# A change to a kernel

A Trainium2 kernel in raw Bass. Each change is traced through the code before it is run; then its result is given, and at the end why.

## The kernel

This version passes the check below. Parts that the changes do not touch are left out, as marked.

~~~python
from contextlib import ExitStack
import concourse.bass as bass
from concourse import mybir
F32 = mybir.dt.float32
F32R = mybir.dt.float32r
U32 = mybir.dt.uint32
ALU = mybir.AluOpType
ACT = mybir.ActivationFunctionType
AX = mybir.AxisListType
B, C, HH = 32, 256, 14
HW = HH * HH
IMGS = 2
CH = IMGS * HW
T = B // IMGS
SUB = 98
NSUB = CH // SUB
PADW = 16
PADHW = PADW * PADW
WID = 64
KC = 16
E0 = 32
NH, NE, HD, HID = 8, 16, 32, 128
NEG = -3.0e38
EPS_LN_C, EPS_LN_T, EPS_BN = 1e-6, 1e-5, 1e-5
SLOTS = 10
# ... lines 26 to 44 stand in the diff
    return slice(t * size, (t + 1) * size) if isinstance(t, int) else bass.ds(t * size, size)
def build(nc, x, c1T, c2T, c3T, invts, lut1, lut2, lut3, bn1, bn2, bn3, routerT, w_moe,
          se_w1T, se_b1, se_w2T, se_b2, se_wgT, se_bg, wm, bm, emb, w1, b1, w2, b2, wo, bo, out):
    with ExitStack() as ctx:
        def sb(name, shape, dt=F32):
            return ctx.enter_context(nc.sbuf_tensor(name, shape, dt))
# ... lines 51 to 63 left out
        V = sb("V", [128, 2, T, CH])
        BIG = sb("BIG", [128, E0 * 2 * C])
        OUT = BIG[:, 0:2 * T * CH].rearrange("p (h t c) -> p h t c", h=2, t=T)
        YS = sb("YS", [128, T, 2, IMGS])
        xs = sb("xs", [128, 2, 2, CH])
        vv = sb("vv", [128, 2, 2, CH])
        vr = sb("vr", [128, 2, CH], F32R)
        sq = sb("sq", [128, 2, CH])
        rs = sb("rs", [128, CH])
        nm = sb("nm", [SUB, NSUB, 64])
        nmT = sb("nmT", [64, 2, CH], F32R)
# ... lines 75 to 80 stand in the diff
        bnb = sb("bnb", [128, 2])
        bnt = sb("bnt", [128, 2])
        gb1 = sb("gb1", [64, 2])
        gb2 = sb("gb2", [64, 2])
        gb3 = sb("gb3", [128, 2, 2])
        inv = sb("inv", [128, 3])
        inv2 = sb("inv2", [128, 3])
        mean_w = sb("mean_w", [128, 128])
# ... lines 89 to 95 stand in the diff
        eps_t = sb("eps_t", [128, 1])
        psM = ctx.enter_context(nc.psum_tensor("psM", [128, 512], F32))
        psN = ctx.enter_context(nc.psum_tensor("psN", [128, 2, 512], F32))
        psS = ctx.enter_context(nc.psum_tensor("psS", [128, 2, 512], F32))
        psZ = ctx.enter_context(nc.psum_tensor("psZ", [128, 2, 512], F32))
        psO = ctx.enter_context(nc.psum_tensor("psO", [128, 512], F32))
        ypad_d = nc.dram_tensor("ypad_d", [WID, B * PADHW + 64], F32)
        x_v = x.rearrange("(t b) (h p) w -> t p h b w", b=IMGS, h=2)
        out_v = out.rearrange("(t b) (h p) w -> t p h b w", b=IMGS, h=2)
        s_const = sem("s_const")
        s_go = sem("s_go")
        def wait_alone(eng, s, value):
            if isinstance(value, int):
                wait(eng, s, value)
            else:
                count = eng.snap(eng.to_reg(value))
                eng.wait_ge(s_go, 1)
                eng.wait_ge(s, count)
        def dma_x(eng, t, n, u, free, need, landed):
            wait(eng, free, need)
            for h in range(2):
                src = x_v[t:t + 1] if isinstance(t, int) else x_v[bass.ds(t, 1)]
                eng.dma_start(xs[:, u, h].rearrange("p (b w) -> p b w", b=IMGS),
                              src[0, :, h]).then_inc(landed[u], 16)
        s_set = sem("s_set")
        s_iota = sem("s_iota")
        with nc.Block() as block:
            @block.sync
            def _(eng):
                eng.dma_start(inv[:], invts.partition_broadcast(128)).then_inc(s_const, 16)
# ... lines 126 to 129 left out
            @block.gpsimd
            def _(eng):
                eng.memset(mean_w[:], 1.0 / C)
                eng.memset(ones_c[:], 1.0)
# ... lines 134 to 163 stand in the diff
        class Norm:
            def __init__(self, name, eps):
                self.eps = eps
                self.mean, self.dev, self.sqr, self.var, self.log, self.rstd, self.done = (
                    sem(f"{name}_{x}") for x in ("mean", "dev", "sqr", "var", "log", "rstd", "done"))
            def pe_mean(self, eng, t, src):
                for h in range(2):
                    m = eng.matmul(psM[:, 0:CH], mean_w[:], src[:, h], start=(h == 0), stop=(h == 1))
                m.then_inc(self.mean, 1)
            def dve_dev(self, eng, t, src, dst):
                wait(eng, self.mean, t + 1)
                eng.tensor_tensor(dst, src, psM[:, 0:CH].unsqueeze(1).to_broadcast([128, 2, CH]),
# ... lines 176 to 179 left out
            def pe_var(self, eng, t):
                wait(eng, self.sqr, t + 1)
                for h in range(2):
                    m = eng.matmul(psM[:, 0:CH], mean_w[:], sq[:, h], start=(h == 0), stop=(h == 1))
                m.then_inc(self.var, 1)
            def act_rstd(self, eng, t):
                wait(eng, self.var, t + 1)
                wait(eng, self.done, t)
                eng.activation(rs[:], psM[:, 0:CH], ACT.Ln, bias=self.eps[:, 0:1]).then_inc(self.log, 1)
                wait(eng, self.log, t + 1)
                eng.activation(rs[:], rs[:], ACT.Exp, scale=-0.5).then_inc(self.rstd, 1)
# ... lines 191 to 197 stand in the diff
                    return c2.enter_context(nc.sbuf_tensor(f"{name}_{n}", shape, dt))
                cen = sb2("cen", [KP, blocks, KC])
                per = cols // blocks // KC
                wb = sb2("wb", [KP, blocks, per, KC])
                cb = sb2("cb", [KP, blocks, per, KC])
                wb_r = sb2("wb_r", [KP, blocks, per * KC], F32R)
# ... lines 204 to 213 stand in the diff
                with nc.Block() as block:
                    @block.sync
                    def _(eng):
                        eng.dma_start(cen[:], cT).then_inc(S["cen"], 16)
                        eng.dma_start(lut_s[:], lut.rearrange("(j p) o -> p j o", p=128)).then_inc(S["cen"], 16)
                        if "setup_dma" in prep:
                            prep["setup_dma"](eng, env)
                        eng.wait_ge(S["cen"], 32)
                    @block.vector
                    def _(eng):
                        if "setup_dve" in prep:
                            prep["setup_dve"](eng, env)
                        eng.memset(nmT[:].bitcast(F32), 0.0)
                        eng.wait_ge(S["cen"], 32)
# ... lines 228 to 233 left out
                        eng.tensor_scalar(cb[:], cb[:], inv[0:KP, which:which + 1], None, ALU.mult).then_inc(S["w"], 1)
# ... lines 235 to 237 left out
                        eng.wait_ge(S["bias"], 1)
                        eng.tensor_copy(bias_t[:], psO[:, 0:J]).then_inc(S["bias"], 1)
                    @block.gpsimd
                    def _(eng):
                        eng.wait_ge(S["w"], 2)
                        for w_ in (wb, cb):
                            for b in range(blocks):
                                m = eng.affine_select(out=w_[:, b], in_=w_[:, b], compare_op=ALU.is_ge, fill=0.0,
                                                      base=0, pattern=[[-extent, per], [0, KC]],
                                                      channel_multiplier=1)
                        m.then_inc(S["w"], 1)
                        eng.wait_ge(S["w"], 3)
                        for w_ in (wb, cb):
                            for b in range(blocks):
                                m = eng.affine_select(out=w_[:, b], in_=w_[:, b], compare_op=ALU.is_ge, fill=0.0,
                                                      base=extent - 1, pattern=[[extent, per], [0, KC]],
                                                      channel_multiplier=-1)
                        m.then_inc(S["w"], 1)
                    @block.tensor
                    def _(eng):
# ... lines 258 to 260 left out
                        for j in range(J):
                            m = eng.matmul(psO[:, j:j + 1], cbf[:, j * per_tile:(j + 1) * per_tile],
                                           ones_c[0:KP, :], start=True, stop=True)
                        m.then_inc(S["bias"], 1)
                    @block.scalar
# ... lines 266 to 298 stand in the diff
                                for dst, src, b, lo, hi in n_scores(env, u, s):
                                    K = src.shape[0]
                                    eng.matmul(dst, src, wb_r[0:K, b, lo:hi], start=True, stop=False)
# ... lines 302 to 310 stand in the diff
                                m.then_inc(S["tr"], 1)
                        def back(k, t, n, u):
                            if k < J:
                                g = t * J + k
                                if k == 0:
                                    wait_alone(eng, S["nmt"], t + 1)
                                wait_alone(eng, S["exp"], g - 1)
                                w_, src = t_scores(env, wb, k, u)
# ... lines 319 to 385 stand in the diff
                @block.vector
                def _(eng):
                    for h in range(halves):
                        m = eng.bn_aggr(aggr[0:P, h], stats[0:P, h].rearrange("p t k -> p (t k)"))
                    m.then_inc(s, 1)
                    eng.wait_ge(s, 3)
                    g = gb[0:P].unsqueeze(1) if halves == 1 else gb[:]
                    eng.tensor_tensor(bns[0:P, 0:halves], bnt[0:P, 0:halves], g[:, :, 0], ALU.mult).then_inc(s, 1)
                    eng.wait_ge(s, 4)
                    eng.tensor_tensor(bnt[0:P, 0:halves], aggr[0:P, 0:halves, 0], bns[0:P, 0:halves],
                                      ALU.mult).then_inc(s, 1)
# ... lines 397 to 399 left out
                def _(eng):
                    eng.wait_ge(s, 1)
                    eng.activation(bnt[0:P, 0:halves], aggr[0:P, 0:halves, 1], ACT.Ln,
                                   bias=eps_t[0:P, 0:1]).then_inc(s, 1)
                    eng.wait_ge(s, 2)
                    eng.activation(bnt[0:P, 0:halves], bnt[0:P, 0:halves], ACT.Exp, scale=-0.5).then_inc(s, 1)
        def a_sync(eng, env, k, t, n, u):
# ... lines 407 to 437 stand in the diff
        def a_t(env, wb, j, u):
            q = 32 * (j % 4)
# ... lines 440 to 446 stand in the diff
            with nc.Block() as block:
                @block.vector
                def _(eng):
                    eng.memset(ypad[:], 0.0).then_inc(s_pad0, 1)
                @block.scalar
                def _(eng):
                    eng.wait_ge(s_pad0, 1)
                    for t in range(T):
                        src = OUT[0:WID, 0, t].rearrange("p (b r w) -> p b r w", b=IMGS, r=HH)
                        for b in range(IMGS):
                            m = eng.activation(ypad[:, t * IMGS + b, 1:1 + HH, 1:1 + HH], src[:, b], ACT.Relu,
                                               bias=bnb[0:WID, 0:1], scale=bns[0:WID, 0:1])
                    m.then_inc(s_pad, 1)
                @block.sync
                def _(eng):
                    eng.wait_ge(s_pad, 1)
                    flat = ypad[:].rearrange("p b r w -> p (b r w)")
                    eng.dma_start(ypad_d.ap()[:, 0:B * PADHW], flat).then_inc(s_padst, 16)
                    eng.dma_start(ypad_d.ap()[:, B * PADHW:], flat[:, 0:64]).then_inc(s_padst, 16)
                    eng.wait_ge(s_padst, 32)
        def b_memory(sb2):
            size = 8 * IMGS * HH * PADW
            free = BIG[0:72, 2 * T * CH:2 * T * CH + size].rearrange("p (g c) -> p g c", g=8)
# ... lines 470 to 476 stand in the diff
                    src = ypad_d.ap()[:, off:off + B * PADHW].rearrange("(g c) (t b r) -> t c g b r", g=8, b=IMGS, r=PADHW)
                    src = (src[t:t + 1] if isinstance(t, int) else src[bass.ds(t, 1)])[0]
                    for b in range(IMGS):
                        eng.dma_start(pat[u][tap:tap + 64:9, :, b * HH * PADW:(b + 1) * HH * PADW],
                                      src[:, :, b, 0:HH * PADW]).then_inc(env["ld"][u], 16)
        def b_pool(eng, env, k, t, n, u):
            if k == 1:
                wait_alone(eng, env["ld"][u], (n + 1) * 16 * 9 * IMGS)
                wait_alone(eng, env["S"]["nsc"], t * NSUB)
                src = env["mem"]["pat"][u].rearrange("p g (r w) -> p g r w", w=PADW)[:, :, :, 0:HH]
                dst = env["mem"]["pat_r"][:].rearrange("p g (r w) -> p g r w", w=HH)
                eng.tensor_copy(dst, src).then_inc(env["S"]["src"], 1)
        def b_n(env, u, s):
            flat = psN[0:SUB].rearrange("p a b -> p (a b)")
            for g in range(8):
                v = env["mem"]["pat_r"][:, g, s * SUB:(s + 1) * SUB]
                yield (flat[:, g * 128:(g + 1) * 128], v, g, 0, 128)
        def b_t(env, wb, j, u):
            v = env["mem"]["pat"][u][:, j].rearrange("p (r w) -> p r w", w=PADW)[:, :, 0:HH]
            return wb[:, j].rearrange("p a k -> p (a k)"), v
        amm("b", 8, 72, 64, WID, 1, c2T, lut2, 8, 9, b_n, b_t,
            dict(memory=b_memory, sync=b_sync, pool=b_pool), 1)
        bn_coefs("b", 1, WID, gb2)
        def c_memory(sb2):
# ... lines 501 to 507 stand in the diff
        def c_pool(eng, env, k, t, n, u):
            if k == 1:
                wait_alone(eng, env["S"]["relu"], t + 1)
                wait_alone(eng, env["S"]["nsc"], t * NSUB)
                eng.tensor_copy(env["mem"]["y_r"][:], env["mem"]["y"][:, u]).then_inc(env["S"]["src"], 1)
        def c_n(env, u, s):
            yield (psN[0:SUB, 0, 0:256], env["mem"]["y_r"][:, s * SUB:(s + 1) * SUB], 0, 0, 256)
        def c_t(env, wb, j, u):
            w_ = wb[:].rearrange("p b a k -> p (b a k)")[32 * j:32 * j + 32, j * 128:(j + 1) * 128]
            return w_, env["mem"]["y"][32 * j:32 * j + 32, u]
        amm("c", 2, 64, 16, C, 2, c3T.rearrange("p (b k) -> p b k", b=1), lut3, 1, 4, c_n, c_t,
            dict(memory=c_memory, act=c_act, pool=c_pool), 0)
        bn_coefs("c", 2, 128, gb3)
        NT = T * NSUB
# ... lines 522 to 525 left out
        xn_d = nc.dram_tensor("xn_d", [NT * SUB, C], F32)
# ... lines 527 to 529 left out
        def sbd(name, shape, dt=F32):
            return d_ctx.enter_context(nc.sbuf_tensor(name, shape, dt))
        w_moe_s = BIG
        router_s = sbd("router_s", [128, 2, E0])
        before = sbd("before", [SUB, SUB])
# ... lines 535 to 548 left out
        D = {k: sem(f"d_{k}") for k in ("w", "set", "pre", "relu", "x1", "vst", "tr", "ev", "lgd", "rt", "exp",
# ... lines 550 to 552 left out
        with nc.Block() as block:
# ... lines 554 to 558 left out
            def _(eng):
                eng.memset(ones_s[:], 1.0)
                eng.memset(before[:], 1.0).then_inc(D["set"], 1)
                eng.iota(iota_i[:, 0:E0], pattern=[[-1, E0]], base=E0, channel_multiplier=0).then_inc(D["set"], 1)
                eng.wait_ge(D["set"], 2)
                eng.affine_select(out=before[:], in_=before[:], compare_op=ALU.is_ge, fill=0.0, base=-1,
                                  pattern=[[1, SUB]], channel_multiplier=-1)
# ... lines 566 to 569 left out
        with nc.Block() as block:
            @block.sync
            def _(eng):
                def front(k, t, n, u):
                    if k == 0:
                        wait(eng, D["vst"], t - 1)
                        dma_x(eng, t, n, u, dn.dev, t - 1, d_ld)
                def back(k, t, n, u):
                    if k == 4:
                        wait(eng, D["ev"], t * NSUB + NSUB)
                        dst = xn_d.ap().rearrange("(t s p) c -> t p s c", p=SUB, s=NSUB)[at_chunk(t)][0]
                        eng.dma_start(dst, xnb[:, u]).then_inc(d_xst[u], 16)
                staged(eng, front, back)
                for u in range(2):
                    eng.wait_ge(d_xst[u], T // 2 * 16)
            @block.vector
            def _(eng):
                def front(k, t, n, u):
                    ts = at_chunk(t)
# ... lines 589 to 594 left out
                    if k == 1:
                        wait(eng, d_ld[u], (n + 1) * 32)
                        wait(eng, D["relu"], t + 1)
                        eng.tensor_tensor(xs[:, u], xs[:, u], vv[:, u], ALU.add).then_inc(D["x1"], 1)
                    if k == 2:
                        dn.dve_dev(eng, t, xs[:, u], vv[:, u])
                    if k == 7:
                        dn.dve_norm(eng, t, vv[:, u], vv[:, u]).then_inc(dn.done, 1)
                def back(k, t, n, u):
                    if k not in (4, 5, 6):
                        return
                    count = [{4: 0, 5: 13, 6: 15}[k]]
                    def step(ins):
                        ins.then_inc(D["rt"], 1)
                        count[0] += 1
                        wait_alone(eng, D["rt"], t * RT + count[0])
# ... lines 611 to 613 left out
                    if k == 4:
                        wait(eng, D["lgd"], t + 1)
                        step(eng.tensor_copy(L(LG), psN[0:SUB, 0, 0:NSUB * E0].rearrange("p (s e) -> p s e", s=NSUB)))
                        src = LG
                        for j, mask in ((0, M1), (1, M2)):
# ... lines 619 to 624 left out
                            if j == 0:
# ... lines 626 to 629 left out
                                src = LG2
                        eng.tensor_tensor(L(M2), L(EQ), many(3), ALU.is_equal).then_inc(D["rt"], 1)
                        assert count[0] == 11
                    if k == 5:
                        wait_alone(eng, D["rt"], t * RT + 12)
                        eng.tensor_tensor(L(MASK), L(M1), L(M2), ALU.add).then_inc(D["rt"], 1)
                        wait_alone(eng, D["exp"], t + 1)
# ... lines 637 to 654 left out
            def _(eng):
                def front(k, t, n, u):
                    if k == 0:
# ... lines 658 to 660 left out
                        m.then_inc(D["relu"], 1)
# ... lines 662 to 666 left out
                def back(k, t, n, u):
                    if k < NSUB:
                        wait(eng, D["tr"], t * NSUB + k + 1)
                        if k == 0:
                            wait(eng, d_xst[u], n * 16)
                        eng.activation(xnb[:, u, k], psS[0:SUB, k % 2, 0:C], ACT.Copy).then_inc(D["ev"], 1)
                    if k == 4:
                        wait(eng, D["rt"], t * RT + 12)
                        eng.activation(lg[:, EX], lg[:, DL], ACT.Exp).then_inc(D["exp"], 1)
# ... lines 676 to 678 left out
                def front(k, t, n, u):
                    if k == 1:
                        wait_alone(eng, D["x1"], t + 1)
                        eng.tensor_copy(V[:, :, at_chunk(t)].rearrange("p h t c -> p h (t c)"),
                                        xs[:, u]).then_inc(D["vst"], 1)
                staged(eng, front, nothing)
            @block.tensor
            def _(eng):
                def front(k, t, n, u):
                    if k == 1:
                        wait(eng, D["x1"], t + 1)
                        wait(eng, dn.log, t)
                        dn.pe_mean(eng, t, xs[:, u])
                    if k == 2:
                        dn.pe_var(eng, t)
                def back(k, t, n, u):
# ... lines 695 to 709 left out
                    if k == 5:
                        wait_alone(eng, D["rt"], t * RT + 13)
                        for s in range(NSUB):
                            dst = psN[0:SUB, 1, s * E0:(s + 1) * E0]
# ... lines 714 to 721 left out
        with nc.Block() as block:
# ... lines 723 to 730 left out
            def _(eng):
                count = [0]
                def step(ins):
                    ins.then_inc(D["mid"], 1)
                    count[0] += 1
                    eng.wait_ge(D["mid"], count[0])
                cnt, tl, base, ends = (flat[0:SUB, 32 * i:32 * i + 32] for i in range(4))
# ... lines 738 to 776 left out
        with nc.Block() as block:
# ... lines 778 to 780 left out
                def front(k, t, n, u):
                    if k == 0:
                        wait_alone(eng, g_sc[u], n * 16 * NSUB * 2)
                        eng.tensor_copy(idx[:, u], SLOT[:, at_chunk(t)].rearrange("p t s j -> p (t s j)")).then_inc(G["ix"], 1)
                staged(eng, front, nothing, slots=1)
            @block.sync
            def _(eng):
# ... lines 788 to 791 left out
                def front(k, t, n, u):
                    if k == 0:
                        wait(eng, g_sc[u], n * 16 * NSUB * 2)
                        src = xn_d.ap().rearrange("(t s p) c -> t p s c", p=SUB, s=NSUB)[at_chunk(t)][0]
                        eng.dma_start(xnb[:, u], src).then_inc(g_ld[u], 16)
# ... lines 797 to 805 left out
                def front(k, t, n, u):
                    if k == 0:
                        wait_alone(eng, G["ix"], t + 1)
                        wait_alone(eng, g_ld[u], (n + 1) * 16)
                        for s in range(NSUB):
                            for j in range(2):
                                eng.indirect_dma_start(
                                    xg_d.ap(), bass.IndirectOffsetOnAxis(ap=idx[:, u, 2 * s + j:2 * s + j + 1], axis=0),
                                    xnb[:, u, s], None).then_inc(g_sc[u], 16)
# ... lines 815 to 817 left out
        X = {k: sem(f"x_{k}") for k in ("tr", "ev", "mm", "y")}
# ... lines 819 to 826 left out
                def front(k, t, n, u):
                    wait(eng, X["tr"], t - 1)
                    eng.dma_start(xr[:, u], xg_d.ap()[at_chunk(t, ROWS)]).then_inc(x_ld[u], 16)
# ... lines 830 to 832 left out
                def front(k, t, n, u):
                    wait_alone(eng, x_ld[u], (n + 1) * 16)
                    wait_alone(eng, X["ev"], t - 1)
                    for h in range(2):
                        m = eng.transpose(psS[:, u, h * 128:(h + 1) * 128], xr[:, u, h * 128:(h + 1) * 128], ident[:])
                    m.then_inc(X["tr"], 1)
                def back(k, t, n, u):
                    e = eng.value_load(EID[0:1, at_chunk(t)], min_val=0, max_val=E0 - 1)
                    wait(eng, X["ev"], t + 1)
                    wait(eng, X["y"], t - 1)
                    for h in range(2):
                        m = eng.matmul(psZ[:, u, 0:C], xt[:, u, h * 128:(h + 1) * 128],
                                       w_moe_s[:, bass.ds(e * (2 * C) + h * C, C)], start=(h == 0), stop=(h == 1))
                    m.then_inc(X["mm"], 1)
# ... lines 847 to 849 left out
                def front(k, t, n, u):
                    wait(eng, X["tr"], t + 1)
                    wait(eng, X["mm"], t - 1)
                    eng.activation(xt[:, u], psS[:, u, 0:C], ACT.Copy).then_inc(X["ev"], 1)
# ... lines 854 to 856 left out
                def back(k, t, n, u):
                    wait(eng, X["mm"], t + 1)
                    wait(eng, x_st[u], n * 16)
                    eng.tensor_copy(yr[:, u], psZ[:, u, 0:C]).then_inc(X["y"], 1)
# ... lines 861 to 863 left out
                def back(k, t, n, u):
                    wait(eng, X["y"], t + 1)
                    eng.dma_start(yg_d.ap()[at_chunk(t, ROWS)], yr[:, u]).then_inc(x_st[u], 16)
# ... lines 867 to 886 left out
                def back(k, t, n, u):
                    if k == 2:
                        wait_alone(eng, H["x2"], t + 1)
                        eng.tensor_copy(V[:, :, at_chunk(t)].rearrange("p h t c -> p h (t c)"), xs[:, u]).then_inc(H["vst"], 1)
                    if k == 5:
                        wait_alone(eng, gn.done, t + 1)
                        eng.tensor_copy(OUT[:, :, at_chunk(t)].rearrange("p h t c -> p h (t c)"), vv[:, u]).then_inc(H["vst"], 1)
# ... lines 894 to 930 left out
                def back(k, t, n, u):
                    if k == 3:
                        wait(eng, gn.var, t)
                        gn.act_square(eng, t, vv[:, u])
                    if k == 4:
                        gn.act_rstd(eng, t)
# ... lines 937 to 959 left out
        with ExitStack() as c3:
            def sb3(name, shape):
                return c3.enter_context(nc.sbuf_tensor(name, shape, F32))
# ... lines 963 to 988 left out
                    def step(ins):
                        ins.then_inc(s_se["dve"], 1)
                        count[0] += 1
                        eng.wait_ge(s_se["dve"], count[0])
# ... lines 993 to 1041 left out
        wt_d = nc.dram_tensor("wt_d", [T, NH * NE, CH], F32)
        HE = NH * NE
        f_ctx = phase()
        def sbf(name, shape, dt=F32):
            return f_ctx.enter_context(nc.sbuf_tensor(name, shape, dt))
# ... lines 1047 to 1098 left out
                    def step(ins):
                        ins.then_inc(FD["rt"], 1)
                        count[0] += 1
                        wait_alone(eng, FD["rt"], t * FR + count[0])
# ... lines 1103 to 1134 left out
                def front(k, t, n, u):
                    if k == 1:
                        wait_alone(eng, FD["x3"], t + 1)
                        eng.tensor_copy(V[:, :, at_chunk(t)].rearrange("p h t c -> p h (t c)"), xs[:, u]).then_inc(FD["vst"], 1)
# ... lines 1139 to 1141 left out
                def back(k, t, n, u):
                    if k == 1:
                        wait(eng, FD["hs"], t + 1)
                        eng.dma_start(hs_d.ap()[at_chunk(t)][0].rearrange("(h p) c -> p h c", h=2),
                                      hs[:, u]).then_inc(f_hst[u], 16)
                    if k == 7:
                        wait(eng, FD["wt"], t + 1)
                        eng.dma_start(wt_d.ap()[at_chunk(t)][0], wts[:, u]).then_inc(f_wst[u], 16)
# ... lines 1150 to 1155 left out
                def front(k, t, n, u):
                    if k == 1:
                        wait(eng, fn.var, t)
                        fn.act_square(eng, t, vv[:, u])
                    if k == 2:
                        fn.act_rstd(eng, t)
# ... lines 1162 to 1179 left out
                def front(k, t, n, u):
                    if k == 1:
                        wait(eng, FD["x3"], t + 1)
                        wait(eng, fn.log, t)
                        fn.pe_mean(eng, t, xs[:, u])
                        fn.pe_var(eng, t)
# ... lines 1186 to 1228 left out
        Q = {k: sem(f"q_{k}") for k in ("w", "set", "hi", "lo", "mm1", "gel", "mm2", "gs", "fold", "comb",
# ... lines 1230 to 1263 left out
                eng.tensor_copy(w1_r[:], w1_s[:]).then_inc(Q["hi"], 1)
# ... lines 1265 to 1304 left out
                        eng.tensor_copy(x_r[:, half], stk[:, half]).then_inc(Q["hi"], 1)
# ... lines 1306 to 1471 left out
~~~

## The check

Each version is built for the chip and then run in the instruction-level simulator with its race detector on. The run must end, and the outputs must be finite and agree with the reference within bounds. A version can fail by a data race, a semaphore race, a deadlock, NaN or inf, wrong values, a read of memory that it has not written, or a refusal by the build. The simulator fills memory that was never written with NaN and refuses most reads of bytes that still belong to an earlier tile.

## Change 1, to the kernel above

~~~diff
--- before.py
+++ after.py
@@ -26,19 +26,22 @@
 def wait(eng, sem, value):
     if not (isinstance(value, int) and value <= 0):
         eng.wait_ge(sem, value)
-def staged(eng, front, back, count=T, slots=SLOTS):
-    def step(a, b):
+def staged(eng, front, back, count=T, slots=SLOTS, late=None):
+    def step(s, i=0):
         for k in range(slots):
-            if a is not None:
-                front(k, *a)
-            if b is not None:
-                back(k, *b)
-    step((0, 0, 0), None)
-    step((1, 0, 1), (0, 0, 0))
-    with eng.Fori(0, count // 2 - 1) as i:
-        step((i * 2 + 2, i + 1, 0), (i * 2 + 1, i, 1))
-        step((i * 2 + 3, i + 1, 1), (i * 2 + 2, i + 1, 0))
-    step(None, (count - 1, count // 2 - 1, 1))
+            for lag, part in enumerate((front, back, late)):
+                t = s - lag
+                if part is not None and (t >= 0 if isinstance(i, int) else True) and t < count:
+                    part(k, i * 2 + t, i + t // 2, t % 2)
+    first = 1 if late is None else 2
+    for s in range(first + first % 2):
+        step(s)
+    first += first % 2
+    with eng.Fori(0, (count - first) // 2) as i:
+        step(first, i)
+        step(first + 1, i)
+    for s in range(count, count + (1 if late is None else 2)):
+        step(s)
 def nothing(k, t, n, u):
     pass
 def at_chunk(t, size=1):
@@ -75,6 +78,8 @@
         ex = sb("ex", [128, 2, CH])
         at = sb("at", [128, 2, CH])
         rz = sb("rz", [128, 2, CH])
+        rh = sb("rh", [128, CH], F32R)
+        rS = sb("rS", [128, CH], F32R)
         stats = sb("stats", [128, 2, T, 6])
         aggr = sb("aggr", [128, 2, 2])
         bns = sb("bns", [128, 2])
@@ -89,7 +94,13 @@
         ident = sb("ident", [128, 128])
         ones_c = sb("ones_c", [128, 1])
         ones_r = sb("ones_r", [128, 128], F32R)
-        group_w = sb("group_w", [128, 128])
+        z_sel = sb("z_sel", [128, 3, 32])
+        b_sel = sb("b_sel", [128, 2, 128])
+        b_sel_r = sb("b_sel_r", [128, 2, 128], F32R)
+        second8 = sb("second8", [128, 8])
+        second16 = sb("second16", [128, 4])
+        in8 = sb("in8", [128, 2])
+        lows = sb("lows", [128, 1])
         ind = sb("ind", [64, 1024])
         ind_r = sb("ind_r", [64, 1024], F32R)
         eps_c = sb("eps_c", [128, 1])
@@ -134,30 +145,57 @@
                 eng.memset(eps_c[:], EPS_LN_C)
                 eng.memset(eps_t[:], EPS_LN_T)
                 eng.memset(ident[:], 0.0)
-                eng.memset(group_w[:], 1.0)
+                eng.memset(z_sel[:], 1.0)
+                eng.memset(z_sel[:, 0].rearrange("p (x g b) -> p x g b", g=2, b=8)[:, :, 1], 0.0)
+                eng.memset(z_sel[:, 1].rearrange("p (x g b) -> p x g b", g=2, b=8)[:, :, 0], 0.0)
+                eng.memset(b_sel[:], 0.0)
+                eng.memset(second8[:], 1.0)
+                eng.memset(second16[:], 1.0)
                 eng.memset(ind[:], 1.0).then_inc(s_iota, 1)
                 eng.wait_ge(s_iota, 1)
                 eng.affine_select(out=ident[:], in_=ident[:], compare_op=ALU.not_equal, fill=1.0, base=0,
                                   pattern=[[-1, 128]], channel_multiplier=1)
                 eng.affine_select(out=ind[:], in_=ind[:], compare_op=ALU.is_ge, fill=0.0, base=0,
                                   pattern=[[1, 1024]], channel_multiplier=-KC)
-                gv = group_w[:].rearrange("p (a b) -> p a b", b=KC)
-                eng.affine_select(out=gv, in_=gv, compare_op=ALU.is_ge, fill=0.0, base=0,
-                                  pattern=[[-KC, 8], [0, KC]], channel_multiplier=1).then_inc(s_iota, 1)
+                zv = z_sel[:].rearrange("p j (x b) -> p (j x) b", b=8)
+                eng.affine_select(out=zv, in_=zv, compare_op=ALU.is_ge, fill=0.0, base=0,
+                                  pattern=[[0, 12], [-KC, 8]], channel_multiplier=1)
+                eng.affine_select(out=second8[:], in_=second8[:], compare_op=ALU.is_ge, fill=0.0, base=-8,
+                                  pattern=[[-16, 8]], channel_multiplier=1)
+                eng.affine_select(out=second16[:], in_=second16[:], compare_op=ALU.is_ge, fill=0.0, base=-16,
+                                  pattern=[[-32, 4]], channel_multiplier=1).then_inc(s_iota, 1)
                 eng.wait_ge(s_iota, 2)
                 eng.affine_select(out=ind[:], in_=ind[:], compare_op=ALU.is_ge, fill=0.0, base=KC - 1,
                                   pattern=[[-1, 1024]], channel_multiplier=KC)
-                eng.affine_select(out=gv, in_=gv, compare_op=ALU.is_ge, fill=0.0, base=KC - 1,
-                                  pattern=[[KC, 8], [0, KC]], channel_multiplier=-1).then_inc(s_iota, 1)
-                eng.wait_ge(s_iota, 3)
+                eng.affine_select(out=zv, in_=zv, compare_op=ALU.is_ge, fill=0.0, base=KC - 1,
+                                  pattern=[[0, 12], [KC, 8]], channel_multiplier=-1)
+                eng.affine_select(out=second8[:], in_=second8[:], compare_op=ALU.is_ge, fill=0.0, base=15,
+                                  pattern=[[16, 8]], channel_multiplier=-1)
+                eng.affine_select(out=second16[:], in_=second16[:], compare_op=ALU.is_ge, fill=0.0, base=31,
+                                  pattern=[[32, 4]], channel_multiplier=-1).then_inc(s_iota, 1)
+                bv = b_sel[:].rearrange("p g (a b) -> p g a b", b=KC)
+                for r in range(16):
+                    eng.wait_ge(s_iota, 3 + r)
+                    eng.affine_select(out=bv, in_=bv, compare_op=ALU.not_equal, fill=1.0, base=-8 * r,
+                                      pattern=[[0, 2], [-1, 8], [0, KC]], channel_multiplier=1).then_inc(s_iota, 1)
                 eng.tensor_copy(ind_r[:], ind[:])
-                eng.tensor_copy(ones_r[:], ones_c[:].to_broadcast([128, 128])).then_inc(s_iota, 1)
+                eng.tensor_copy(ones_r[:], ones_c[:].to_broadcast([128, 128]))
             @block.vector
             def _(eng):
                 eng.wait_ge(s_const, 64)
                 eng.tensor_scalar(inv2[:], inv[:], 2.0, None, ALU.mult).then_inc(s_set, 1)
                 eng.wait_ge(s_set, 1)
                 eng.tensor_scalar(inv[:], inv[:], -1.0, None, ALU.mult).then_inc(s_go, 1)
+                eng.wait_ge(s_iota, 3)
+                eng.tensor_reduce(in8[:, 1:2], second8[:], AX.X, ALU.max)
+                eng.tensor_reduce(lows[:], second16[:], AX.X, ALU.max).then_inc(s_set, 1)
+                eng.wait_ge(s_set, 2)
+                eng.tensor_scalar(lows[:], lows[:], -1.0, None, ALU.mult)
+                eng.tensor_scalar(in8[:, 0:1], in8[:, 1:2], -1.0, 1.0, ALU.mult, ALU.add).then_inc(s_set, 1)
+                eng.wait_ge(s_set, 3)
+                eng.wait_ge(s_iota, 19)
+                for g in range(2):
+                    eng.tensor_scalar(b_sel_r[:, g], b_sel[:, g], in8[:, g:g + 1], None, ALU.mult)
             @block.scalar
             def _(eng):
                 eng.preload_act_table_set("natural_log_exp_and_others")
@@ -191,7 +229,7 @@
             def dve_norm(self, eng, t, d, dst):
                 wait_alone(eng, self.rstd, t + 1)
                 return eng.tensor_tensor(dst, d, rs[:].unsqueeze(1).to_broadcast([128, 2, CH]), ALU.mult)
-        def amm(name, J, KP, ncb, O, which, cT, lut, blocks, extent, n_scores, t_scores, prep, out_half):
+        def amm(name, J, KP, ncb, O, which, cT, lut, blocks, extent, n_scores, t_scores, prep, out_half, n0=2):
             cols = ncb * KC
             with phase() as c2:
                 def sb2(n, shape, dt=F32):
@@ -204,10 +242,11 @@
                 cb_r = sb2("cb_r", [KP, blocks, per * KC], F32R)
                 lut_s = sb2("lut_s", [128, J, O])
                 bias_t = sb2("bias_t", [128, J])
+                exs = sb2("exs", [128, 2, J, CH])
                 mem = prep["memory"](sb2)
                 S = {x: sem(f"{name}_{x}") for x in (
-                    "cen", "w", "bias", "src", "nsc", "max", "tr", "nmt", "sc", "exp", "z", "rec", "div", "lut",
-                    "out", "relu")}
+                    "cen", "w", "bias", "src", "nsc", "max", "tr", "nmt", "sc", "exp", "z", "rec", "hi", "inv",
+                    "bc", "mul", "lut", "out", "relu", "vst")}
                 ld = [sem(f"{name}_ld{u}") for u in range(2)]
                 norm = Norm(name, eps_c) if prep.get("norm") else None
                 env = dict(S=S, ld=ld, norm=norm, mem=mem)
@@ -266,33 +305,27 @@
                     def _(eng):
                         if "setup_act" in prep:
                             prep["setup_act"](eng, env)
-                Zb = 2 if O <= 64 else 1
-                outs = [psO] if O <= 64 else [psO, psZ[:, 1]]
+                outs = [psO] if O <= 64 else [psO, psN[:, 1]]
                 OP = min(O, 128)
+                ZR = 32 * min(J, 4)
+                trk = n0 + NSUB
+                zk = max(trk + 1, J + 2)
+                slots = max(zk + 1, J + 4)
                 with nc.Block() as block:
                     @block.sync
                     def _(eng):
                         if "sync" in prep:
-                            staged(eng, lambda k, t, n, u: prep["sync"](eng, env, k, t, n, u), nothing)
-                        if "sync_end" in prep:
-                            prep["sync_end"](eng, env)
+                            staged(eng, lambda k, t, n, u: prep["sync"](eng, env, k, t, n, u), None, slots=slots)
                     @block.gpsimd
                     def _(eng):
-                        def back(k, t, n, u):
-                            if 1 <= k <= J:
-                                g = t * J + k - 1
-                                wait(eng, S["rec"], g + 1)
-                                wait(eng, S["lut"], g - 1)
-                                eng.tensor_tensor(at[:, (k - 1) % 2], ex[:, (k - 1) % 2], rz[:, (k - 1) % 2],
-                                                  ALU.mult).then_inc(S["div"], 1)
-                        staged(eng, lambda k, t, n, u: prep["pool"](eng, env, k, t, n, u), back)
+                        staged(eng, lambda k, t, n, u: prep["pool"](eng, env, k, t, n, u), None, slots=slots)
                     @block.tensor
                     def _(eng):
                         def front(k, t, n, u):
                             if "pe" in prep:
                                 prep["pe"](eng, env, k, t, n, u)
-                            if 2 <= k < 2 + NSUB:
-                                s = k - 2
+                            if n0 <= k < trk:
+                                s = k - n0
                                 if s == 0:
                                     wait_alone(eng, S["src"], t + 1)
                                 wait_alone(eng, S["max"], t * NSUB + s)
@@ -302,9 +335,9 @@
                                     m = eng.matmul(dst, ones_r[0:K, 0:SUB], cb_r[0:K, b, lo:hi],
                                                    start=False, stop=True)
                                 m.then_inc(S["nsc"], 1)
-                            if k == 2 + NSUB:
+                            if k == trk:
                                 wait_alone(eng, S["max"], t * NSUB + NSUB)
-                                wait_alone(eng, S["nmt"], t)
+                                wait_alone(eng, S["rec"], t - 1)
                                 for s in range(NSUB):
                                     m = eng.transpose(psM[0:ncb, s * SUB:(s + 1) * SUB], nm[:, s, 0:ncb],
                                                       ident[0:SUB, 0:SUB])
@@ -319,67 +352,92 @@
                                 eng.matmul(psS[:, k % 2, 0:CH], w_, src, start=True, stop=False)
                                 eng.matmul(psS[:, k % 2, 0:CH], ind_r[:, k * 128:(k + 1) * 128],
                                            nmT[:, u, :], start=False, stop=True).then_inc(S["sc"], 1)
-                            if 1 <= k <= J:
-                                g = t * J + k - 1
-                                wait(eng, S["exp"], g + 1)
-                                wait(eng, S["rec"], g + 1 - Zb)
-                                eng.matmul(psZ[:, (k - 1) % Zb, 0:CH], group_w[:], ex[:, (k - 1) % 2],
-                                           start=True, stop=True).then_inc(S["z"], 1)
-                            if 2 <= k <= J + 1:
-                                j = k - 2
-                                wait_alone(eng, S["div"], t * J + j + 1)
+                            if k == zk:
+                                wait_alone(eng, S["exp"], t * J + J)
+                                wait_alone(eng, S["nmt"], min(t + 2, T) if isinstance(t, int) else t + 2)
+                                for j in range(J):
+                                    q = 32 * (j % 4)
+                                    m = eng.matmul(psM[q:q + 32, 0:CH], z_sel[:, j // 4 if J > 4 else 2], exs[:, u, j],
+                                                   start=(j < 4), stop=(j + 4 >= J), tile_position=(0, q))
+                                m.then_inc(S["z"], 1)
+                        def late(k, t, n, u):
+                            if 3 <= k < J + 3:
+                                j = k - 3
+                                if j == 0:
+                                    wait_alone(eng, S["inv"], t + 1)
+                                wait_alone(eng, S["mul"], t * J + j - 1)
+                                q = 32 * (j % 4)
+                                eng.matmul(psZ[:, j % 2, 0:CH], b_sel_r[q:q + 32, j // 4], rS[q:q + 32],
+                                           start=True, stop=True).then_inc(S["bc"], 1)
+                            if 4 <= k < J + 4:
+                                j = k - 4
+                                wait_alone(eng, S["mul"], t * J + j + 1)
                                 if j == 0:
                                     wait_alone(eng, S["out"], t)
                                 for o, dst in enumerate(outs):
                                     m = eng.matmul(dst[0:OP, 0:CH], lut_s[:, j, o * 128:o * 128 + OP],
                                                    at[:, j % 2], start=(j == 0), stop=(j == J - 1))
                                 m.then_inc(S["lut"], 1)
-                        staged(eng, front, back)
+                        staged(eng, front, back, slots=slots, late=late)
                     @block.vector
                     def _(eng):
                         def front(k, t, n, u):
                             if "dve" in prep:
                                 prep["dve"](eng, env, k, t, n, u)
-                            if 2 <= k < 2 + NSUB:
-                                s = k - 2
+                            if n0 <= k < trk:
+                                s = k - n0
                                 wait(eng, S["nsc"], t * NSUB + s + 1)
                                 if s == 0:
                                     wait(eng, S["tr"], t)
                                 flat = psN[0:SUB].rearrange("p a b -> p (a b)")[:, 0:cols]
                                 eng.tensor_reduce(nm[:, s, 0:ncb], flat.rearrange("p (c k) -> p c k", k=KC), AX.X,
                                                   ALU.max, negate=True).then_inc(S["max"], 1)
-                        def back(k, t, n, u):
-                            if 1 <= k <= J:
-                                g = t * J + k - 1
-                                wait(eng, S["z"], g + 1)
-                                wait(eng, S["div"], g - 1)
-                                eng.reciprocal(rz[:, (k - 1) % 2], psZ[:, (k - 1) % Zb, 0:CH]).then_inc(S["rec"], 1)
-                            if k == SLOTS - 1:
+                        def late(k, t, n, u):
+                            if k == 0:
+                                wait(eng, S["z"], t + 1)
+                                eng.reciprocal(rz[0:ZR, 0], psM[0:ZR, 0:CH]).then_inc(S["rec"], 1)
+                            if k == 1:
+                                wait(eng, S["hi"], t + 1)
+                                wait_alone(eng, S["bc"], t * J)
+                                eng.scalar_tensor_tensor(out=rS[0:ZR], in0=rh[0:ZR].bitcast(F32), scalar=lows[0:ZR, 0:1],
+                                                         in1=rz[0:ZR, 0], op0=ALU.mult, op1=ALU.add).then_inc(S["inv"], 1)
+                            if 3 <= k < J + 3:
+                                j = k - 3
+                                wait(eng, S["bc"], t * J + j + 1)
+                                wait(eng, S["lut"], t * J + j - 1)
+                                eng.tensor_tensor(at[:, j % 2], exs[:, u, j], psZ[:, j % 2, 0:CH],
+                                                  ALU.mult).then_inc(S["mul"], 1)
+                            if k == J + 3:
                                 wait_alone(eng, S["lut"], t * J + J)
+                                ts = at_chunk(t)
                                 for o, dst in enumerate(outs):
                                     oh = out_half if len(outs) == 1 else o
-                                    ts = slice(t, t + 1) if isinstance(t, int) else bass.ds(t, 1)
                                     eng.bn_stats(stats[0:OP, o, ts], dst[0:OP, 0:CH])
-                                    m = eng.tensor_copy(OUT[0:OP, oh, ts],
-                                                        dst[0:OP, 0:CH].unsqueeze(1))
+                                    m = eng.tensor_copy(OUT[0:OP, oh, ts], dst[0:OP, 0:CH].unsqueeze(1))
                                 m.then_inc(S["out"], 1)
-                        staged(eng, front, back)
+                        staged(eng, front, None, slots=slots, late=late)
                     @block.scalar
                     def _(eng):
                         def front(k, t, n, u):
                             if "act" in prep:
                                 prep["act"](eng, env, k, t, n, u)
-                            if k == 2 + NSUB:
+                            if k == trk:
                                 wait(eng, S["tr"], t + 1)
+                                wait_alone(eng, S["sc"], (t - 1) * J)
                                 eng.activation(nmT[0:ncb, u], psM[0:ncb, 0:CH], ACT.Copy).then_inc(S["nmt"], 1)
                         def back(k, t, n, u):
                             if k < J:
-                                g = t * J + k
-                                wait(eng, S["sc"], g + 1)
-                                wait(eng, S["div"], g - 1)
-                                eng.activation(ex[:, k % 2], psS[:, k % 2, 0:CH], ACT.Exp,
+                                wait(eng, S["sc"], t * J + k + 1)
+                                if k == 0:
+                                    wait_alone(eng, S["mul"], (t - 1) * J)
+                                eng.activation(exs[:, u, k], psS[:, k % 2, 0:CH], ACT.Exp,
                                                bias=bias_t[:, k:k + 1]).then_inc(S["exp"], 1)
-                        staged(eng, front, back)
+                        def late(k, t, n, u):
+                            if k == 1:
+                                wait(eng, S["rec"], t + 1)
+                                wait(eng, S["inv"], t)
+                                eng.activation(rh[0:ZR], rz[0:ZR, 0], ACT.Copy).then_inc(S["hi"], 1)
+                        staged(eng, front, back, slots=slots, late=late)
         def bn_coefs(name, halves, P, gb):
             s = sem(f"{name}_bn")
             with nc.Block() as block:
@@ -407,31 +465,31 @@
             if k == 0:
                 dma_x(eng, t, n, u, env["norm"].dev, t - 1, env["ld"])
         def a_pe(eng, env, k, t, n, u):
-            if k == 0:
+            if k == 1:
                 wait(eng, env["ld"][u], (n + 1) * 32)
-                wait(eng, env["S"]["nmt"], t)
+                wait(eng, env["S"]["rec"], t - 1)
                 env["norm"].pe_mean(eng, t, xs[:, u])
-            if k == 1:
+            if k == 2:
                 env["norm"].pe_var(eng, t)
         def a_dve(eng, env, k, t, n, u):
-            if k == 0:
-                wait(eng, env["S"]["lut"], (t - 1) * 8)
+            if k == 1:
+                wait(eng, env["S"]["sc"], (t - 1) * 8)
+                wait_alone(eng, env["S"]["vst"], t - 1)
                 env["norm"].dve_dev(eng, t, xs[:, u], vv[:, u])
-            if k == 1:
+            if k == 3:
                 env["norm"].dve_norm(eng, t, vv[:, u], vv[:, u]).then_inc(env["norm"].done, 1)
         def a_act(eng, env, k, t, n, u):
-            if k == 0:
+            if k == 1:
                 wait(eng, env["norm"].var, t)
                 env["norm"].act_square(eng, t, vv[:, u])
-            if k == 1:
+            if k == 2:
                 env["norm"].act_rstd(eng, t)
         def a_pool(eng, env, k, t, n, u):
-            if k == 1:
+            if k == 3:
                 wait_alone(eng, env["norm"].done, t + 1)
                 wait_alone(eng, env["S"]["nsc"], t * NSUB)
                 eng.tensor_copy(vr[:], vv[:, u]).then_inc(env["S"]["src"], 1)
-                ts = slice(t, t + 1) if isinstance(t, int) else bass.ds(t, 1)
-                eng.tensor_copy(V[:, :, ts].rearrange("p h t c -> p h (t c)"), vv[:, u])
+                eng.tensor_copy(V[:, :, at_chunk(t)].rearrange("p h t c -> p h (t c)"), vv[:, u]).then_inc(env["S"]["vst"], 1)
         def a_n(env, u, s):
             for b in range(2):
                 yield (psN[0:SUB, b, :], vr[:, b, s * SUB:(s + 1) * SUB], b, 0, 512)
@@ -440,7 +498,7 @@
             w_ = wb[:].rearrange("p b a k -> p b (a k)")[q:q + 32, j // 4, (j % 4) * 128:(j % 4) * 128 + 128]
             return w_, vv[q:q + 32, u, j // 4, :]
         amm("a", 8, 128, 64, WID, 0, c1T.rearrange("(h p) k -> p h k", p=128), lut1, 2, 4, a_n, a_t,
-            dict(memory=lambda sb2: None, norm=True, sync=a_sync, pe=a_pe, dve=a_dve, act=a_act, pool=a_pool), 0)
+            dict(memory=lambda sb2: None, norm=True, sync=a_sync, pe=a_pe, dve=a_dve, act=a_act, pool=a_pool), 0, n0=4)
         bn_coefs("a", 1, WID, gb1)
         with nc.sbuf_tensor("ypad", [WID, B, PADW, PADW], F32) as ypad:
             s_pad0, s_pad, s_padst = sem("s_pad0"), sem("s_pad"), sem("s_padst")
@@ -470,7 +528,7 @@
             return dict(pat=[free, sb2("pat", [72, 8, IMGS * HH * PADW])], pat_r=sb2("pat_r", [72, 8, CH], F32R))
         def b_sync(eng, env, k, t, n, u):
             if k == 0:
-                wait(eng, env["S"]["lut"], (t - 1) * 8)
+                wait(eng, env["S"]["sc"], (t - 1) * 8)
                 pat = env["mem"]["pat"]
                 for tap in range(9):
                     off = (tap // 3) * PADW + tap % 3
@@ -501,7 +559,7 @@
             return dict(y=sb2("y", [WID, 2, CH]), y_r=sb2("y_r", [WID, CH], F32R))
         def c_act(eng, env, k, t, n, u):
             if k == 0:
-                wait_alone(eng, env["S"]["lut"], (t - 1) * 2)
+                wait_alone(eng, env["S"]["sc"], (t - 1) * 2)
                 ts = slice(t, t + 1) if isinstance(t, int) else bass.ds(t, 1)
                 eng.activation(env["mem"]["y"][:, u], OUT[0:WID, 1, ts].rearrange("p t c -> p (t c)"), ACT.Relu,
                                bias=bnb[0:WID, 0:1], scale=bns[0:WID, 0:1]).then_inc(env["S"]["relu"], 1)
~~~

### Trace

1. Hunks in order.
- `staged`: rebuilt with parts at lags 0, 1, 2; Fori from `first`.
- Buffers: adds `rh`, `rS` (F32R, 784 B each) and selectors; removes `group_w`. Setup adds gpsimd selects on `s_iota` and vector reductions on `s_set`.
- `amm`: adds `n0`, `exs` [128,2,J,CH], and semaphores hi, inv, bc, mul, vst; drops div. `outs` moves its second bank from `psZ[:,1]` to `psN[:,1]`.
- Block body: gpsimd loses the multiply. PE sums Z into psM with `tile_position`, then broadcasts through `b_sel_r`. DVE and ACT gain `late`.
- a preps: slots shifted; a/b/c preps: waits moved from lut to sc.

2. `staged` by hand, T = B//2 (B not printed; the old loop already needs T even). Without `late`: first=1, then 1+1=2, so steps 0 and 1 are static. Fori then runs (T-2)/2 trips of step(2,i), step(3,i), and step(T) ends it. In step(2,i), front gets t=2: (2i+2, i+1, 0), and back gets t=1: (2i+1, i, 1). These equal the old values. In the loop `t < count` is tested on 2 and 3, so T≥4 is needed. With `late`: first=2, steps 0 and 1, the same loop, late at t=0: (2i, i, 0), then steps T and T+1. In step(T), i=0 is an int, front fails t<T, back T-1, late T-2. Every chunk is covered once. `back=None` is handled by `part is not None`. Some other callers pass `nothing`, which is harmless.

3. Setup on gpsimd. Memsets of z_sel run whole, then strided halves, on one engine without a wait between. Each core works its own 16 partitions in order, and both writes stay on the same partitions; the earlier code had no such overlapping pair. Does the race detector see WAW on one queue? The Trainium skill's GPSIMD page says only that a read of partitions a different core wrote needs a wait; the same partitions on the same core run in program order. The kernel's waits between successive affine_selects (read after write) are kept: `wait_ge(s_iota, 1)`, then 2, then 3+r.

4. s_iota counts: memset 1, second16 first pass 2, second pass 3, then sixteen selects each waiting 3+r and incrementing to 19. The vector waits at 3 and 19. At `wait_ge(s_iota, 3)`, second8's last select precedes the incrementing select on the same strict queue. Old code used the same form: ind and gv incremented only on the last. The final tensor_copy lost its increment; any reader sits in a later Block. ind_r copied ind after s_iota 3, which is covered.

5. Selector values. z_sel viewed as 12×8 columns: entry (j,x,b) survives where 0 ≤ p-16b ≤ 15, so column block b picks center group p//16=b. For slot 0, x g b with 32 = 2·2·8: g=1 zeroed, so columns 0–7 and 16–23 carry the 8 groups. Slot 1 carries columns 8–15 and 24–31. Slot 2 carries all four copies. Thus psM row q+r for j<4 is Z of group r%8 of tile j where (r//8) is even, and tile j+4 where odd.

6. b_sel: fill 1 where p - 8r - a = 0, for r 0..15; p = 8r+a, so a = p%8. Column (a,k) is 1 on partitions with p%8=a. For tile j, b_sel_r[q:q+32, j//4] masks by in8: second8[p,y]=1 when 8≤p-16y≤15, so in8[:,1]=1 on odd eights and in8[:,0]=1-that. Rows for parity g: two per group, r in the low 16 and r+16. lows=-1 where 16≤p%32≤31, else 0.

7. rS = rh·lows + rz. Low 16 rows: rz written as F32R, which rounds to hi. High 16 rows: rz - hi, the residual. Their sum through ones restores 1/Z. For J=2 (c), slot 2 of z_sel gives four copies and b_sel_r[..., 0] takes rows 0–7 and 16–23: hi and residual. Values hold for both.

8. in8's order: `tensor_reduce(in8[:,1:2])` without increment, `lows` reduction increments s_set to 2; then in8 and lows read. in8's write is an earlier DVE instruction than the incrementing one; the queue is FIFO. Then lows multiplied in place and in8[:,0:1] incremented to 3. b_sel_r reads in8 after wait 3 and b_sel after 19. The reduction over X of a 0/1 tensor with max is fine. inv2's wait at 1 and s_go at 1 are untouched. b_sel_r is F32R written by tensor_scalar, a rounding producer. Nothing printed shows another waiter on `s_set` or `s_iota`.

9. Z on PE: `tile_position=(0, q)`, K=128, M=32, output partitions q:q+32: the column tile matches the output's start. F32 operands z_sel and exs. Accumulation: start for j<4, stop when j+4≥J. j=0..3 start in separate quadrants; j=4..7 accumulate in theirs. `first_mm` clears bank × quadrants written, so quadrants are independent. J=2: j 0 and 1, start and stop both true. ZR=64 matches. Concurrent column tiles may share a bank on disjoint partitions; all are row tile 0.

10. psM's sharing. Per step s: norm mean (chunk s), var, transposes into psM at trk, Z of chunk s-1 at zk>trk, reciprocal late at step s+1, k=0. Config a: n0=4, NSUB=CH/SUB=392/98=4, trk=8, zk=max(9,10)=10, slots=max(11,12)=12. Next pe_mean(t) at k=1 waits `S["rec"], t-1`: chunk t-2's Z (done in step t-1) read by reciprocal. Right. Transposes wait `rec, t-1` too, for configs b and c. Z(t') waits `nmt ≥ t'+2`, the transpose evacuated; at the end `min(t+2, T)` for ints. In the loop t=2i+2 is at most T-2, +2=T. Fine. At static back t=0: nmt 2, from step 1's trk=8 <10 on ACT. For the last back t=T-1: min gives T. Fine. DVE dev reads psM before var: sqr follows dev. Act Ln reads psM var; log → before transposes? Transposes follow src, which follows norm.done. Fine. The Z matmul overwriting the mean is likewise after.

11. Is nm free? `tr` wait at s==0 before rewriting nm is unchanged. psN: c's outs use psN[:,1] rather than psZ[:,1]. c_n uses psN[0:SUB,0,0:256], cols=256, bank 0 only. a and b have O=64, outs=[psO]. So psN bank 1 is free in c. b's cols 1024 use both, with no conflict. psO: bias_t copy finished earlier in its Block.

12. psZ now two banks, [:, j%2], with bc(j) waiting `mul ≥ tJ+j-1`: mul of j-2 done. at[:, j%2] write waits `lut ≥ tJ+j-1`. lut at k=j+4 waits mul tJ+j+1. Next chunk's first: bc(t,0) waits mul ≥ tJ-1, fine. rS overwrite at late k=1 waits `bc ≥ tJ`: all of chunk t-1's. rh overwrite waits `inv ≥ t`. rz[0:ZR,0] overwrite by reciprocal(t): readers are ACT copy (hi) and scalar_tensor_tensor(t-1) on DVE; hi(t-1) was waited by that DVE instruction before it. But the reciprocal's WAR against the previous stt is on the same engine, in order, with bc completion intervening.

13. stt reads rz[0:ZR,0], written by reciprocal on the same DVE. It waits `hi ≥ t+1`; hi came after ACT waited rec t+1. RAW ordered transitively. rh is F32R bitcast; rz and rh start in partition 0. Its scalar lows is SBUF [P,1] at the same start. Legal.

14. exs: ACT exp(t,k) writes exs[:,u,k], waits at k=0 `mul ≥ (t-1)J`: chunk t-2's multiplies done. mul(t-2) needs the Z matmul of t-2 via inv, rec, z, so the PE reader is covered. psS[:, k%2] written by sc waits `exp ≥ g-1`. Fine.

15. nmT[:,u] write at trk in chunk t waits `sc ≥ (t-1)J`: chunks up to t-2 done. Fine. vv[:,u] written by dev at t waits sc (t-1)·8 and vst t-1: V copy of t-2. vr copy is on gpsimd before it, also covered. Who else reads vv? act_square same chunk. b: pat free after sc (t-1)8; b_pool's copy of pat precedes via src, nsc, max, tr, nmt. c: y the same.

16. Deadlock, config a, step s order. PE k=0: sc(s-1,0); k=1: mean; k=2: var, and so on; late bc at k=3.. for s-2. In slot k=1 PE front waits rec t-1, i.e. reciprocal of t-2 at DVE late k=0, step s. DVE there waits z(t-2), PE step s-1 k=10. Good. DVE k=1: front runs first: dev(t) waits sc (t-1)·8, i.e. PE back of step s-1, good; mean from PE k=1. Then late stt waits hi: ACT late k=1. ACT front k=1: square waits dev; back k=1 exp(s-1,1) needs sc from PE k=1 back; `env["norm"].var` wait t is past. Late then hi. PE k=1 back: sc(s-1,1) waits exp g-1=exp count of 0 earlier. Fine.

17. PE k=2: pe_var waits sqr, ACT k=1 front, needs only dev. sc(2) waits exp ≥ tJ+1, ACT k=0: exp(0) waits mul (t-1)J for back t=s-1: chunk s-3's multiplies, DVE step s-1. Good. PE k=3 late bc(0) waits inv, DVE k=1. ACT k=2 act_rstd: var. DVE k=3 front dve_norm waits rstd, ACT k=2; late mul(0) waits bc. PE k=4: front waits src (gpsimd k=3, after DVE norm at k=3). DVE k=3 then waits bc(0), PE k=3: no cycle. PE k=4 front nsc s=0 waits max t·NSUB, past. Late k=4: bc(1), then lut(0) waits mul(0), DVE k=3. DVE k=4 front waits nsc; late mul(1).

18. PE k=5: front nsc waits max 4t+1, DVE k=4 front. bc(2) waits mul ≥1. lut(1) waits mul 2: DVE k=4 late. PE k=8 transposes wait max 4t+4, DVE k=7. ACT k=8 nmT. PE k=10: zk waits exp tJ+J: ACT k=7; nmt t+2: ACT k=8. Late bc(7); k=11: lut(7). DVE k=11: lut waits. `out ≥ t` at lut(0) is past. Slots 12 cover k=11. No cycle.

19. b: n0=2, trk=6, zk=max(7,10)=10, slots 12. PE k=2 nsc waits src from gpsimd k=1: needs ld and nsc t·4, past; sync k=0 waits sc (t-1)8, past. c: J=2, trk=6, zk=7, slots 8. PE late bc at 3,4, lut at 4,5; DVE k=5 stats. ACT k=0 relu waits sc (t-1)·2. Fine. c's OUT: c reads OUT half 1 chunk t, and out_half spans halves 0 and 1: late t-2 writes OUT[:,1,t-2], previously read by ACT at t-2. Ordered through relu, sc and so on. b's output out_half=1, a's 0: unchanged.

20. bn_stats reads dst, then tensor_copy; out increments on the copy. lut(t+1,0) waits out t+1. For c, the bn stats read psN[:,1] on DVE while nsc writes bank 0. Fine. psM bank: c's ACT reads psM at trk, PE Z waits nmt. DVE reciprocal reading psM versus PE transposes of t in step s: transposes wait rec t-1. In the drain, Z(T-1) in step T overwrites psM from Z(T-2): in b and c, step T has no front, so nothing on PE waits for rec T-1! Reciprocal(T-2) is at DVE step T k=0. Z(T-1) at step T k=zk waits exp TJ and nmt T only. PE late in step T, k=3: bc(T-2) waits `inv ≥ T-1`, which follows hi(T-2) and rec(T-2). It is at k=3, before zk. So ordered. In the loop likewise.

21. Order within `wait_alone` snaps: `inv ≥ t+1` in-loop also waits s_go; fine. `wait(eng, S["hi"], t+1)` then `wait_alone` matches the printed form elsewhere. `wait(…, (t-1)*J)` with Fori values t≥1 gives nonnegative values; c_act at t=2 gives 2. `rec, t-1` in the loop starts at 1. `wait(eng, S["lut"], t*J + j - 1)` in late at t=0, i=0 trip: j=0 gives -1 as a register value! late in step(2,i): t = i*2+0, so t·J+0-1 = -1 on the first loop trip, since steps 0 and 1 never run late. Likewise PE `wait_alone(S["mul"], t*J+j-1)` = -1. The value is an expression, so `value <= 0` is not skipped. Is any other register wait negative here? `rec, t-1`: t≥2. `mul, (t-1)*J` in back: t=1 gives 0. `exp, g-1`: back t≥1, so at least J-1. So only late reaches -1.

22. Does that stop? A wait-ge of -1 holds for a signed compare; for an unsigned 32-bit one the semaphore never reaches 4294967295. Earlier code never met this: its back in the loop starts at t=1 and so does every `t*J+j-1`; fronts start at 2. The later phases' `X["y"], t-1` in back are at t=1, giving 0. So the passing code always kept loop waits nonnegative. The Trainium skill does not say how a register wait treats a negative count, nor whether the builder bounds it. The instances: PE k=3 of the first trip with j=0, and DVE k=3 with j=0. The unsigned case stops both engines there; a range check on the expression would refuse it.

23. Space: `exs` for J=8 is 2·8·392·4=25088 B per partition. BIG is 32·512·4=65536 B; V and the rest depend on T, and left-out lines hold more, so the total cannot be formed. CH=392 makes rh and rS 1568 B each, which corrects step 1's 784 B. b's wb, cb, and copies at 8·128·4=4096 B each, pat 8·448·4=14336 B, pat_r 12544 B.

24. Weighing. Values, banks, and slot orders close. The one new access not closed by a printed line is the first-trip value -1 in `wait_alone(eng, S["mul"], t * J + j - 1)` and `wait(eng, S["lut"], t * J + j - 1)`: signed it passes at once, unsigned it hangs. The next risk is space from `exs`. Since the behaviour for -1 is not shown, the verdict cannot rest on it; the forecast is a pass with reduced confidence, a hang being the main alternative. The riskiest new access in itself, Z overwriting psM, is closed by `wait_alone(eng, S["inv"], t + 1)` ahead of zk.

Verdict before the run: it passes the check (chance of passing: 57 in 100).

### Result

The version was refused by the build.

~~~text
AssertionError: ran out of SBUF while allocating tensor b_pat (dt.float32[72, 8, 448]); need 14336B, have 2272B (base=227072, top=229344)
  line 555, in build: amm("b", 8, 72, 64, WID, 1, c2T, lut2, 8, 9, b_n, b_t,
  line 246, in amm: mem = prep["memory"](sb2)
  line 528, in b_memory: return dict(pat=[free, sb2("pat", [72, 8, IMGS * HH * PADW])], pat_r=sb2("pat_r", [72, 8, CH], F32R))
  line 236, in sb2: return c2.enter_context(nc.sbuf_tensor(f"{name}_{n}", shape, dt))
~~~

## Trying a fix

The message says that `b_pat` needs 14336 B while 2272 B remain; `pat_r`, 8·392·4 = 12544 B, comes next, so phase b is 24608 B short. The added `exs` takes 2·8·392·4 = 25088 B there, and sets the fault off; `rh` and `rS` add 1568 B each in every phase. Step 23 named this space without a total. A repair has to house those values without dropping the two-chunk depth. Phase b has no norm, so `xs`, `vv`, `sq` and `rs` are idle, as are `ex` and `rz[:, 1]`: fourteen [128, CH] tiles. `vr` is idle too, already F32R, and fits `rh` and `rS`. Phases a and c keep their own buffers. Step 21's register counts of -1 are mended as well, by waiting at j = 0 for `t * J`.

~~~diff
--- before.py
+++ after.py
@@ -79,6 +79,4 @@
         at = sb("at", [128, 2, CH])
         rz = sb("rz", [128, 2, CH])
-        rh = sb("rh", [128, CH], F32R)
-        rS = sb("rS", [128, CH], F32R)
         stats = sb("stats", [128, 2, T, 6])
         aggr = sb("aggr", [128, 2, 2])
@@ -243,5 +241,12 @@
                 lut_s = sb2("lut_s", [128, J, O])
                 bias_t = sb2("bias_t", [128, J])
-                exs = sb2("exs", [128, 2, J, CH])
+                spare = prep.get("spare", [])
+                own = sb2("exs", [128, 2 * J - len(spare), CH])
+                exs = spare + [own[:, i] for i in range(2 * J - len(spare))]
+                if "rounded" in prep:
+                    rh, rS = prep["rounded"]
+                else:
+                    rh = sb2("rh", [128, CH], F32R)
+                    rS = sb2("rS", [128, CH], F32R)
                 mem = prep["memory"](sb2)
                 S = {x: sem(f"{name}_{x}") for x in (
@@ -358,5 +363,5 @@
                                 for j in range(J):
                                     q = 32 * (j % 4)
-                                    m = eng.matmul(psM[q:q + 32, 0:CH], z_sel[:, j // 4 if J > 4 else 2], exs[:, u, j],
+                                    m = eng.matmul(psM[q:q + 32, 0:CH], z_sel[:, j // 4 if J > 4 else 2], exs[u * J + j],
                                                    start=(j < 4), stop=(j + 4 >= J), tile_position=(0, q))
                                 m.then_inc(S["z"], 1)
@@ -366,5 +371,5 @@
                                 if j == 0:
                                     wait_alone(eng, S["inv"], t + 1)
-                                wait_alone(eng, S["mul"], t * J + j - 1)
+                                wait_alone(eng, S["mul"], t * J + max(j - 1, 0))
                                 q = 32 * (j % 4)
                                 eng.matmul(psZ[:, j % 2, 0:CH], b_sel_r[q:q + 32, j // 4], rS[q:q + 32],
@@ -405,6 +410,6 @@
                                 j = k - 3
                                 wait(eng, S["bc"], t * J + j + 1)
-                                wait(eng, S["lut"], t * J + j - 1)
-                                eng.tensor_tensor(at[:, j % 2], exs[:, u, j], psZ[:, j % 2, 0:CH],
+                                wait(eng, S["lut"], t * J + max(j - 1, 0))
+                                eng.tensor_tensor(at[:, j % 2], exs[u * J + j], psZ[:, j % 2, 0:CH],
                                                   ALU.mult).then_inc(S["mul"], 1)
                             if k == J + 3:
@@ -431,5 +436,5 @@
                                 if k == 0:
                                     wait_alone(eng, S["mul"], (t - 1) * J)
-                                eng.activation(exs[:, u, k], psS[:, k % 2, 0:CH], ACT.Exp,
+                                eng.activation(exs[u * J + k], psS[:, k % 2, 0:CH], ACT.Exp,
                                                bias=bias_t[:, k:k + 1]).then_inc(S["exp"], 1)
                         def late(k, t, n, u):
@@ -554,5 +559,8 @@
             return wb[:, j].rearrange("p a k -> p (a k)"), v
         amm("b", 8, 72, 64, WID, 1, c2T, lut2, 8, 9, b_n, b_t,
-            dict(memory=b_memory, sync=b_sync, pool=b_pool), 1)
+            dict(memory=b_memory, sync=b_sync, pool=b_pool,
+                 spare=[w_[:, i, h] for w_ in (xs, vv) for i in range(2) for h in range(2)]
+                 + [w_[:, h] for w_ in (sq, ex) for h in range(2)] + [rs[:], rz[:, 1]],
+                 rounded=(vr[:, 0], vr[:, 1])), 1)
         bn_coefs("b", 1, WID, gb2)
         def c_memory(sb2):
~~~

Phase b recovers 14·1568 + 3136 = 25088 B against the 24608 B missing, so 480 B stay free. Phase a holds the same total as before, and later phases regain 3136 B. The new selectors still cost later phases about 2 KB net, and their sizes are left out. The overlapping `z_sel` memsets without a wait, and anything in the simulation that the build refusal hid, are the main remaining risks. Chance of passing: 62 in 100.

The patched version failed with a data race.

~~~text
RaceCondition: Single-core race (core 0)
WRITE(z_sel) without proper synchronization with prior op WRITE(z_sel) which is Pool instruction #10, but this WRITE is only synchronized with Pool instructions through #4.
Prior Instruction I-64 :  PL Memset out=[dt.float32@z_sel_set:[[96, 128], [1, 96]]] mode=Const constant=1065353216 
Current Instruction I-65 :  PL Memset out=[dt.float32@z_sel_set+8:[[96, 128], [16, 2], [1, 8]]] mode=Const constant=0 
~~~

### A second try, on top of the first

The first try cured the space fault, since the kernel now builds and runs; a second fault, which that refusal hid, shows. Pool instruction I-64 sets all 96 columns of `z_sel` to 1.0. I-65 then writes 0 from offset 8 in the pattern [16, 2], [1, 8], which is slot 0's g = 1 half. The earlier write is Pool instruction #10, while the later one is synchronized only through #4. No wait stands between them, as step 3 saw. The slot 1 memset repeats the overlap. Both came with change 1. A repair must order these writes or make them disjoint. Disjoint ones need no semaphore and leave the `s_iota` counts: eight runs of eight columns take their own 1.0 or 0.0, and slot 2 takes 1.0. The selects already wait for `s_iota` 1.

~~~diff
--- before.py
+++ after.py
@@ -144,7 +144,8 @@
                 eng.memset(eps_t[:], EPS_LN_T)
                 eng.memset(ident[:], 0.0)
-                eng.memset(z_sel[:], 1.0)
-                eng.memset(z_sel[:, 0].rearrange("p (x g b) -> p x g b", g=2, b=8)[:, :, 1], 0.0)
-                eng.memset(z_sel[:, 1].rearrange("p (x g b) -> p x g b", g=2, b=8)[:, :, 0], 0.0)
+                eng.memset(z_sel[:, 2], 1.0)
+                for j in range(2):
+                    for r in range(4):
+                        eng.memset(z_sel[:, j, r * 8:r * 8 + 8], 1.0 if r % 2 == j else 0.0)
                 eng.memset(b_sel[:], 0.0)
                 eng.memset(second8[:], 1.0)
~~~

Slot 0 gets ones in runs 0 and 2 and slot 1 in runs 1 and 3, the same values as before, and no column is written twice before `wait_ge(s_iota, 1)`. The other in-place setup writes each have a wait before them. The count of memsets grows, but no semaphore target moves. The remaining risk lies in the pipelined phases, which have not been shown to run, and in accuracy with the reciprocal split in two parts. Chance of passing: 70 in 100.

The patched version passed the check.

The pass confirms room for phase b and race-free `z_sel` writes; it was a simulator run, not a chip run. The patch cures both faults and keeps two-chunk depth by reusing idle buffers. Disjoint memsets add no wait. The change from -1 to 0 was not tested alone, so its need is unproven. In every later chunk the wait at j = 0 asks for one more count, which the same engine has already waited for: PE before the last `lut` matmul of the chunk before, and DVE before that chunk's `bn_stats`. The first try said that later phases regain 3136 B; phase c opens its own `rh` and `rS`, so only the phases after c do. The printed code shows no other place to mend.

## Why change 1 failed

SBUF buffers that are open together add up in each partition, and entering a phase gives nothing back from the outer ones. The change added 30204 B in all while b is allocated: 25088 B of tiles and 5116 B of outer buffers, net of `group_w`. Before it, about 32476 B would have been free against 26880 B needed, so the earlier kernel fitted.

The second fault has a rule of its own. For the race detector, two writes of the same bytes within one Block need a wait or an explicit drain that covers the first one's completion, also when both come from one engine, as here from Pool. Accumulating matmuls on PE of one row tile, as in `pe_mean`, pass without one. The earlier setup kept to this: each in-place `affine_select` had a `wait_ge` on `s_iota` before it, and `group_w` was filled by a single memset.

On a chip. The build refuses this version, so no program exists and nothing reaches a chip.

The trace in hindsight. Step 23 went wrong: "V and the rest depend on T, and left-out lines hold more, so the total cannot be formed". Step 2 had said "B not printed", but `B, C, HH = 32, 256, 14` is printed, so T = 16 and `V` is 50176 B. A lower bound was enough, and left-out lines could only raise it.

The printed buffers outside `amm` come to about 166150 B. b's `cen`, four weight tiles, `lut_s`, `bias_t` and `exs` add 512 + 16384 + 2048 + 32 + 25088 = 44064 B. With `pat` and `pat_r` the sum is about 237100 B. The Trainium skill's SBUF page gives 224 KiB = 229376 B per partition, of which 16 KiB is DMA scratch. Step 24 named `exs` as the next space risk without adding it up.

Step 3 asked the right question about `z_sel` and then let core order answer it, although the check wants a wait. By the Trainium skill's GPSIMD page each Q7 core takes its share of the instructions in turn, and these memsets cover the same partitions, so on a chip the disjoint memsets may only quiet the check. Step 24 was false where it called the value -1 the one new access left open, since the `z_sel` pair was open too.

The value -1 of steps 21 and 22 is really formed in the failing version. The build got through configuration a with it, so no range check refused it there; what it would do in a run is not shown, as the patched version no longer forms it.

To carry over. When a change adds or enlarges buffers in a shared function, as here with one tile per step and chunk, add up the printed allocations of every configuration that shares the function, at the one with the largest extra buffers. If that lower bound already exceeds the partition, left-out lines cannot save it. Then look for bytes written twice on one engine without a wait, accumulating matmuls of one row tile aside: make the writes disjoint or order them.
